# Moving the low half of the keys from VectorE to GpSimd in the window-attention pipeline, with an fp32 staging copy

A Trainium2 kernel in raw Bass, reviewed for correctness before it was run.

## The reference

~~~python
import numpy as np
import jax
import jax.numpy as jnp
def _softmax(x, axis=-1):
    return jax.nn.softmax(x, axis=axis)
def _gelu(x):
    return jax.nn.gelu(x, approximate=True)
def _silu(x):
    return jax.nn.silu(x)
def _sigmoid(x):
    return jax.nn.sigmoid(x)
def _layernorm(x, axis=-1, eps=1e-05):
    m = jnp.mean(x, axis=axis, keepdims=True)
    v = jnp.var(x, axis=axis, keepdims=True)
    return (x - m) / jnp.sqrt(v + eps)
def _scatter_add(tgt, idx, src, axis=0):
    return tgt.at[idx].add(src)
def _segment_sum(src, seg, n):
    return jax.ops.segment_sum(src, seg, n)
kernel_name = 'mk_vit_tower_cls_d1_tok_img256_r4_1a599e'
def setup_inputs(seed: int=0):
    np.random.seed(seed)
    _w = jnp.asarray
    def _rec_inputs():
        import jax
        import jax.numpy as jnp
        _rk = jax.random.key(seed)
        x = -0.000209053 + 0.999977 * jax.random.normal(jax.random.fold_in(_rk, 1), (4, 64, 56, 56), jnp.float32)
        cls_tok = 0.02 * jax.random.normal(jax.random.fold_in(_rk, 5), (1, 1, 64), jnp.float32)
        return (x, cls_tok)
    x, cls_tok = _rec_inputs()
    def _L0_tok_setup():
        import jax, jax.numpy as jnp
        import numpy as np
        B, EMB, HT, WD = (32, 64, 56, 56)
        NH, WS, SHIFTED = (8, 4, True)
        def _rel_indices(ws):
            coords = np.array([[i, j] for i in range(ws) for j in range(ws)])
            rel = coords[None, :, :] - coords[:, None, :] + ws - 1
            return jnp.asarray(rel)
        def _shift_masks(ws):
            m = np.zeros((ws * ws, ws * ws), np.float32)
            s = ws * (ws // 2)
            m[-s:, :-s] = -np.inf
            m[:-s, -s:] = -np.inf
            col = m.reshape(ws, ws, ws, ws).transpose(1, 0, 3, 2).reshape(ws * ws, ws * ws)
            return (jnp.asarray(m), jnp.asarray(col))
        key = jax.random.key(seed)
        ks = jax.random.split(key, 6)
        x = jax.random.normal(ks[0], (B, EMB, HT, WD), jnp.float32)
        s = 1.0 / np.sqrt(EMB)
        w1 = jax.random.uniform(ks[1], (3 * EMB, EMB), jnp.float32, -s, s)
        b1 = jax.random.uniform(ks[2], (3 * EMB,), jnp.float32, -s, s)
        w2 = jax.random.uniform(ks[3], (EMB, EMB), jnp.float32, -s, s)
        b2 = jax.random.uniform(ks[4], (EMB,), jnp.float32, -s, s)
        pos_emb = jax.random.normal(ks[5], (2 * WS - 1, 2 * WS - 1), jnp.float32)
        return {'x': x, 'w1': w1, 'b1': b1, 'w2': w2, 'b2': b2, 'pos_emb': pos_emb}
    _L0_tok_all = _L0_tok_setup()
    _L0_tok_in = {k: v for k, v in _L0_tok_all.items() if k in ('w1', 'b1', 'w2', 'b2', 'pos_emb')}
    del _L0_tok_all
    def _L0_attn_setup():
        import jax, jax.numpy as jnp
        import numpy as np
        C = 64
        key = jax.random.key(seed)
        ks = jax.random.split(key, 9)
        B, N = (4, 1024)
        s = 1.0 / np.sqrt(C)
        x = jax.random.normal(ks[0], (B, N, C), dtype=jnp.float32)
        g_w = jax.random.uniform(ks[1], (C, C), jnp.float32, -s, s)
        g_b = jax.random.uniform(ks[2], (C,), jnp.float32, -s, s)
        theta_w = jax.random.uniform(ks[3], (C, C), jnp.float32, -s, s)
        theta_b = jax.random.uniform(ks[4], (C,), jnp.float32, -s, s)
        phi_w = jax.random.uniform(ks[5], (C, C), jnp.float32, -s, s)
        phi_b = jax.random.uniform(ks[6], (C,), jnp.float32, -s, s)
        W_w = jax.random.uniform(ks[7], (C, C), jnp.float32, -s, s)
        W_b = jax.random.uniform(ks[8], (C,), jnp.float32, -s, s)
        return {'x': x, 'g_w': g_w, 'g_b': g_b, 'theta_w': theta_w, 'theta_b': theta_b, 'phi_w': phi_w, 'phi_b': phi_b, 'W_w': W_w, 'W_b': W_b}
    _L0_attn_all = _L0_attn_setup()
    _L0_attn_in = {k: v for k, v in _L0_attn_all.items() if k in ('g_w', 'g_b', 'theta_w', 'theta_b', 'phi_w', 'phi_b', 'W_w', 'W_b')}
    del _L0_attn_all
    def _L0_ffn_setup():
        import jax, jax.numpy as jnp
        import numpy as np
        B, S, D, H, E, K = (8, 2048, 64, 256, 8, 2)
        key = jax.random.key(seed)
        ks = jax.random.split(key, 7)
        s_in = 1.0 / np.sqrt(D)
        s_hid = 1.0 / np.sqrt(H)
        return {'x': jax.random.normal(ks[0], (B, S, D), dtype=jnp.float32), 'Wg': jax.random.uniform(ks[1], (E, D), jnp.float32, -s_in, s_in), 'bg': jax.random.uniform(ks[2], (E,), jnp.float32, -s_in, s_in), 'W1': jax.random.uniform(ks[3], (E, H, D), jnp.float32, -s_in, s_in), 'b1': jax.random.uniform(ks[4], (E, H), jnp.float32, -s_in, s_in), 'W2': jax.random.uniform(ks[5], (E, D, H), jnp.float32, -s_hid, s_hid), 'b2': jax.random.uniform(ks[6], (E, D), jnp.float32, -s_hid, s_hid)}
    _L0_ffn_all = _L0_ffn_setup()
    _L0_ffn_in = {k: v for k, v in _L0_ffn_all.items() if k in ('Wg', 'bg', 'W1', 'b1', 'W2', 'b2')}
    del _L0_ffn_all
    return {'x': x, 'cls_tok': cls_tok, 'L0_tok_w1': _L0_tok_in['w1'], 'L0_tok_b1': _L0_tok_in['b1'], 'L0_tok_w2': _L0_tok_in['w2'], 'L0_tok_b2': _L0_tok_in['b2'], 'L0_tok_pos_emb': _L0_tok_in['pos_emb'], 'L0_attn_g_w': _L0_attn_in['g_w'], 'L0_attn_g_b': _L0_attn_in['g_b'], 'L0_attn_theta_w': _L0_attn_in['theta_w'], 'L0_attn_theta_b': _L0_attn_in['theta_b'], 'L0_attn_phi_w': _L0_attn_in['phi_w'], 'L0_attn_phi_b': _L0_attn_in['phi_b'], 'L0_attn_W_w': _L0_attn_in['W_w'], 'L0_attn_W_b': _L0_attn_in['W_b'], 'L0_ffn_Wg': _L0_ffn_in['Wg'], 'L0_ffn_bg': _L0_ffn_in['bg'], 'L0_ffn_W1': _L0_ffn_in['W1'], 'L0_ffn_b1': _L0_ffn_in['b1'], 'L0_ffn_W2': _L0_ffn_in['W2'], 'L0_ffn_b2': _L0_ffn_in['b2']}
def reference(x, cls_tok, L0_tok_w1, L0_tok_b1, L0_tok_w2, L0_tok_b2, L0_tok_pos_emb, L0_attn_g_w, L0_attn_g_b, L0_attn_theta_w, L0_attn_theta_b, L0_attn_phi_w, L0_attn_phi_b, L0_attn_W_w, L0_attn_W_b, L0_ffn_Wg, L0_ffn_bg, L0_ffn_W1, L0_ffn_b1, L0_ffn_W2, L0_ffn_b2):
    import jax
    import jax.numpy as jnp
    def _L0_tok_ref(x, w1, b1, w2, b2, pos_emb):
        import jax, jax.numpy as jnp
        import numpy as np
        B, EMB, HT, WD = (32, 64, 56, 56)
        NH, WS, SHIFTED = (8, 4, True)
        def _rel_indices(ws):
            coords = np.array([[i, j] for i in range(ws) for j in range(ws)])
            rel = coords[None, :, :] - coords[:, None, :] + ws - 1
            return jnp.asarray(rel)
        def _shift_masks(ws):
            m = np.zeros((ws * ws, ws * ws), np.float32)
            s = ws * (ws // 2)
            m[-s:, :-s] = -np.inf
            m[:-s, -s:] = -np.inf
            col = m.reshape(ws, ws, ws, ws).transpose(1, 0, 3, 2).reshape(ws * ws, ws * ws)
            return (jnp.asarray(m), jnp.asarray(col))
        b, c, ht, wd = x.shape
        ws, nh = (WS, NH)
        e = c // nh
        xt = x.reshape(b, c, ht * wd).transpose(0, 2, 1)
        qkv = xt @ w1.T + b1
        qkv = qkv.reshape(b, ht, wd, c, 3)
        if SHIFTED:
            qkv = jnp.roll(qkv, (-ws // 2, -ws // 2), axis=(1, 2))
        Wh, Ww = (ht // ws, wd // ws)
        qkv = qkv.reshape(b, Wh, ws, Ww, ws, e, nh, 3)
        qkv = qkv.transpose(0, 6, 1, 3, 2, 4, 5, 7).reshape(b, nh, Wh, Ww, ws * ws, e, 3)
        Q, K, V = (qkv[..., 0], qkv[..., 1], qkv[..., 2])
        scale = jnp.sqrt(jnp.float32(c / nh))
        wei = jnp.einsum('bhijpe,bhijqe->bhijpq', Q, K) / scale
        rel = _rel_indices(ws)
        wei = wei + pos_emb[rel[..., 0], rel[..., 1]]
        if SHIFTED:
            row_mask, col_mask = _shift_masks(ws)
            wei = wei.at[:, :, -1, :].add(row_mask)
            wei = wei.at[:, :, :, -1].add(col_mask)
        attn = jax.nn.softmax(wei, axis=-1)
        out = jnp.einsum('bhijpq,bhijqe->bhijpe', attn, V)
        out = out.reshape(b, nh, Wh, Ww, ws, ws, e)
        out = out.transpose(0, 2, 4, 3, 5, 1, 6).reshape(b, ht, wd, nh * e)
        out = out.reshape(b, ht * wd, c)
        return out @ w2.T + b2
    def _L0_attn_ref(x, g_w, g_b, theta_w, theta_b, phi_w, phi_b, W_w, W_b):
        import jax, jax.numpy as jnp
        import numpy as np
        C = 64
        g_x = jnp.einsum('bnc,dc->bnd', x, g_w) + g_b
        theta_x = jnp.einsum('bnc,dc->bnd', x, theta_w) + theta_b
        phi_x = jnp.einsum('bnc,dc->bnd', x, phi_w) + phi_b
        N = x.shape[1]
        f = jnp.einsum('bic,bjc->bij', phi_x, theta_x) / N
        y = jnp.einsum('bij,bjc->bic', f, g_x)
        W_y = jnp.einsum('bnc,dc->bnd', y, W_w) + W_b
        return W_y + x
    def _L0_ffn_ref(x, Wg, bg, W1, b1, W2, b2):
        import jax, jax.numpy as jnp
        import numpy as np
        B, S, D, H, E, K = (8, 2048, 64, 256, 8, 2)
        gate_scores = jnp.einsum('bsd,ed->bse', x, Wg) + bg
        topk_scores, topk_idx = jax.lax.top_k(gate_scores, K)
        topk_probs = jax.nn.softmax(topk_scores, axis=-1)
        combine = jnp.sum(topk_probs[..., None] * jax.nn.one_hot(topk_idx, E, dtype=x.dtype), axis=-2)
        out = jnp.zeros_like(x)
        for e in range(E):
            h = jax.nn.relu(jnp.einsum('bsd,hd->bsh', x, W1[e]) + b1[e])
            y = jnp.einsum('bsh,dh->bsd', h, W2[e]) + b2[e]
            out = out + combine[..., e:e + 1] * y
        return out
    h = _L0_tok_ref(x, L0_tok_w1, L0_tok_b1, L0_tok_w2, L0_tok_b2, L0_tok_pos_emb)
    h = jnp.concatenate([jnp.broadcast_to(cls_tok, (h.shape[0], 1, h.shape[2])), h], axis=1)
    h = h + _L0_attn_ref(_layernorm(h, axis=-1), L0_attn_g_w, L0_attn_g_b, L0_attn_theta_w, L0_attn_theta_b, L0_attn_phi_w, L0_attn_phi_b, L0_attn_W_w, L0_attn_W_b)
    h = h + _L0_ffn_ref(_layernorm(h, axis=-1), L0_ffn_Wg, L0_ffn_bg, L0_ffn_W1, L0_ffn_b1, L0_ffn_W2, L0_ffn_b2)
    return h
_drawn_inputs = setup_inputs
def setup_inputs(seed=0):
    import zlib
    import numpy as np
    out = dict(_drawn_inputs(seed))
    spreads = {}
    factors = {'cls_tok': 2.684, 'L0_ffn_b1': 3.474, 'L0_ffn_b2': 2.771}
    for name, (base, spread) in spreads.items():
        noise = np.random.default_rng([zlib.crc32(name.encode()), seed]).standard_normal(out[name].shape)
        drawn = base * np.exp(spread * noise) if base else spread * noise
        out[name] = jnp.asarray(drawn.astype(out[name].dtype))
    for name, factor in factors.items():
        out[name] = (out[name] * factor).astype(out[name].dtype)
    return out
~~~

## The kernel before

This version passed the check below.

Parts that the change does not touch are left out, as marked.

~~~python
from contextlib import ExitStack
import numpy as np
import concourse.bass as bass
from concourse import mybir
P = 128
F32 = mybir.dt.float32
F16 = mybir.dt.float16
ALU = mybir.AluOpType
ACT = mybir.ActivationFunctionType
AX = mybir.AxisListType.X
B, C, HT, WD = 4, 64, 56, 56
WS, NH, HE = 4, 8, 8
WIN = WS * WS
WROW = WD // WS
TOK = HT * WD
SEQ = TOK + 1
NW = 2 * WROW
NP = NW // 2
AT = NW * WIN
AB = B * (HT // WS) // 2
ABB = AB // B
T = 512
NT = T // P
NB = TOK // T
TAIL = TOK - NB * T
TW = TAIL + 1
E, HID = 8, 256
NM = HID // P
G1 = B * NB
CH = E * NM
LAG = 3
EPS = 1e-5
SCALE = 1.0 / float(np.sqrt(np.float32(C / NH)))
MASKED = -1e30
TINY = 1e-37
def swin_linattn_moe(nc, x, first, tables, late, ident, cls, f1, fb1, f2, fb2, out):
    ctx = ExitStack()
    with ctx:
        def sb(name, shape, dt=F32):
            return ctx.enter_context(nc.sbuf_tensor(name, shape, dt))
        def sem(name):
            return ctx.enter_context(nc.semaphore(name))
# ... lines 43 to 45 left out
        wst = sb("first_consts", [P, first.shape[1]])
        wq_f, wk_f, wv_f, w2_f, _, bias_q, bias_k, head_m, pair_m, bias_v, b2_bc = \
            places(wst, [P, P, C, C, E, 1, 1, NH, 2, P, C])
        wpk_h = sb("weights_h", [P, 3 * P + E], F16)
# ... lines 50 to 67 left out
        img = sb("img", [P, 2 * HT, WD])
        xs = [sb(f"xs{i}", [P, AT], F16) for i in range(4)]
        xrep = sb("xrep", [P, NP, 4, 2 * WIN], F16)
        k_h, k_l = sb("k_h", [P, AT], F16), sb("k_l", [P, AT], F16)
        q_s = sb("q_s", [P, AT], F16)
        spread_buf = sb("spread_buf", [P, 4, NW * P], F16)
        qx = [spread_buf[:, i, :].rearrange("p (w h q) -> p w h q", h=NH, q=WIN) for i in range(2)]
        sc = [sb(f"sc{i}", [P, AT]) for i in range(2)]
        smax, ssum, srec = ([sb(f"{n}{i}", [P, NW]) for i in range(2)] for n in ("smax", "ssum", "srec"))
        prt = sb("prt", [P, AT])
        pt = sb("pt", [P, 2, AT], F16)
        pt_h, pt_l = pt[:, 0, :], pt[:, 1, :]
        px = [sb(f"px{i}", [P, 2, NP, 2, 2, WIN], F16) for i in range(2)]
# ... lines 81 to 89 left out
        pad = sb("pad", [P, 1])
        ln_m = [sb(f"ln_m{i}", [P, NT, 2]) for i in range(2)]
        ln_v = [sb(f"ln_v{i}", [P, NT]) for i in range(2)]
        ln_r = [sb(f"ln_r{i}", [P, NT]) for i in range(2)]
        ln_n = [sb(f"ln_n{i}", [P, NT, C]) for i in range(2)]
        gcol = sb("gcol", [P, B, C + 1])
        grow = sb("grow", [1, B, C + 1])
        def by_batch(buf, rows):
            return buf[0:rows, 0:B * C].rearrange("p (b c) -> p b c", c=C)
        gright, t1, ft = by_batch(sc[0], P), by_batch(sc[1], C + 1), by_batch(prt, C)
        fw, mp_f = by_batch(sc[0], C), by_batch(sc[1], P)
        mp_h, mp_l = sb("mp_h", [P, B, C], F16), sb("mp_l", [P, B, C], F16)
        cvec = sb("cvec", [P, B, C])
        h2 = [sb(f"h2{i}", [P, NT, C]) for i in range(2)]
        xa = [sb(f"xa{i}", [P, T], F16) for i in range(2)]
        xb = [sb(f"xb{i}", [P, T], F16) for i in range(2)]
        gs = sb("gs", [P, NT, E])
        gcmp = sb("gcmp", [P, NT, E * E])
        gcnt, gmx, gex = sb("gcnt", [P, NT * E]), sb("gmx", [P, NT]), sb("gex", [P, NT, E])
        gsum, grec = sb("gsum", [P, NT]), sb("grec", [P, NT])
        comb = [sb(f"comb{i}", [P, NT, E]) for i in range(2)]
        hh = [sb(f"hh{i}", [P, NM, T], F16) for i in range(2)]
        hl = [sb(f"hl{i}", [P, NM, T], F16) for i in range(2)]
        ye = [sb(f"ye{i}", [P, NT, C]) for i in range(2)]
        yc = sb("yc", [P, NT, C])
        acc = [sb(f"acc{i}", [P, NT, C]) for i in range(2)]
        flat = img[:, :, :].rearrange("p a b -> p (a b)")
        w1_f = flat[:, 0:E * HID]
        f2_f = flat[:, E * HID:E * HID + E * NM * C]
        fb1_f = flat[C:P, HT * WD:HT * WD + E * HID]
        fb2_f = flat[:, HT * WD + E * HID:HT * WD + E * HID + E * C]
        ps = ctx.enter_context(nc.psum_tensor("ps", [P, 8 * 512], F32))
        def bank(i, n=1):
            return ps[:, 512 * i:512 * (i + n)]
        ps_q, ps_k, ps_v = bank(0)[:, 0:AT], bank(1)[:, 0:AT], bank(2, 2)
        ps_s = [bank(4)[:, 0:AT], bank(5)[:, 0:AT]]
        ps_o = [bank(6)[:, 0:AT], bank(7)[:, 0:AT]]
        ps_h = [bank(0), bank(1)]
        ps_g = [bank(4 + b)[:, 0:P + 1] for b in range(B)]
        ps_ye = [bank(4), bank(5)]
        ps_t2 = bank(6).bitcast(F16)[:, 0:NT * P]
        ps_y, ps_gate = bank(7)[:, 0:NT * C], bank(6)[:, NT * C:NT * C + NT * E]
        ACT_HEADS = 5
        def ps_t1(u):
            return bank(2 + u).bitcast(F16)[:, 0:NT * P]
        def z_src(e, m, n):
            return bank(2 * (e % 2) + m)[:, 0:n]
# ... lines 137 to 144 left out
        def o_src(u, ip):
            return ps_o[u][:, ip * AT // 2:(ip + 1) * AT // 2].rearrange("p (j a b) -> p j a b", a=WS, b=WS)
        def o_dst(buf, g, ip):
            return buf[:, bass.ds(g * AT + ip * AT // 2, AT // 2)].rearrange("p (a j b) -> p j a b", a=WS, b=WS)
        names = ("consts tables late vx_zero img_top img w_hi split xs_ready xs_lo xrep_ready k_hi k_lo q_hi q_lo qx_dve qx_act "
                 "qk_done v_done s_done o_done v_hi v_lo sc_ready max_ready shift_ready exp_ready sum_ready rec_ready "
                 "norm_ready pt_ready pt_hi pt_lo px_ready o_hi o_lo sbias zeros "
                 "h_done h_ready lstats lmean lveps lrstd lnorm lhi llo t_done t_copied g_done "
                 "mA mB dstep y_done y_ready cadd xT_ready xa_ready xb_ready gate_done gate_ready gdiff gmax gahead gshift gcount gsel gtotal grec comb_ready mp_hi cls_in kept vb_done vb_ready gexp "
                 "z_done h_hi h_lo e_done ye_ready yc_ready acc_ready stored0 stored1 fw_load fw_stage fw_hi fw_lo acc_init").split()
        S = {n: sem(n) for n in names}
# ... lines 156 to 164 left out
        TOP = 4 * WS
# ... lines 166 to 179 left out
        IMG = 8 * 16
        def attn_steps(stages, loop):
            depth = max(lag for _, lag in stages)
            lead = 8
# ... lines 184 to 198 left out
        def _(sp):
# ... lines 200 to 220 left out
            for b in range(B):
                with sp.Fori(0, NB // 2) as i:
                    for u in range(2):
                        r = i * 2 + u
# ... lines 225 to 241 left out
        def ln_epsilon(dve, m, u, w, nt):
            dve.wait_ge(S["lmean"], m)
            nc.vector.tensor_scalar(ln_v[u][0:w, 0:nt], ln_m[u][0:w, 0:nt, 1], EPS, None, ALU.add).then_inc(S["lveps"], 1)
        def ln_rstd(pool, m, u, w, nt):
            pool.wait_ge(S["lveps"], m)
            nc.gpsimd.tensor_tensor(ln_r[u][0:w, 0:nt], ln_v[u][0:w, 0:nt], half_neg[0:w, 0:nt],
                                    ALU.pow).then_inc(S["lrstd"], 1)
        def ln_normalise(dve, src, m, u, w, nt):
            dve.wait_ge(S["lrstd"], m)
            for t in range(nt):
                ins = nc.vector.tensor_scalar(ln_n[u][0:w, t, :], src[:, t, :], ln_m[u][0:w, t, 0:1],
                                              ln_r[u][0:w, t:t + 1], ALU.subtract, ALU.mult)
            ins.then_inc(S["lnorm"], 1)
        def ln_high(act, m, u, w, nt):
            act.wait_ge(S["lnorm"], m)
            nc.scalar.activation(xt[u][0:w, 0:nt, 0:C], ln_n[u][0:w, 0:nt, :], ACT.Copy).then_inc(S["lhi"], 1)
        def ln_low(pool, m, u, w, nt):
            pool.wait_ge(S["lhi"], m)
            nc.gpsimd.tensor_tensor(xt[u][0:w, 0:nt, C:P], ln_n[u][0:w, 0:nt, :], xt[u][0:w, 0:nt, 0:C],
                                    ALU.subtract).then_inc(S["llo"], 1)
        def blocks_of(engine, stages):
            shape = lambda r: (TW, B) if isinstance(r, int) and r == G1 else (P, NT)
# ... lines 264 to 268 left out
            for s in range(4):
                step(s, s % 2)
            with engine.Fori(2, G1 // 2) as i:
                for u in range(2):
                    step(i * 2 + u, u)
            for s in range(G1, G1 + 5):
                step(s, s % 2)
        CONST, MIX, MIXED, STATS, MOMENTS, EPSILON, RSTD, NORMAL, HIGH, LOW, TURN, COLUMNS, GATE = \
            -12, -9, -8, -7, -6, -5, -4, 3, 5, 5, 8, 9, 11
        GSCORES, COMPARE, AHEAD, COUNT, GEXP, SELECT, TOTAL, WEIGH = 13, 13, 14, 15, 17, 17, 18, 18
        MB = 7
        def mix_out(i, rows):
            return bank(i)[0:rows, 0:B * C].rearrange("p (b c) -> p b c", c=C)
        def expert_blocks(engine, prep, body):
# ... lines 283 to 299 left out
            for u in range(2):
                one(u, u, full)
            with engine.Fori(1, G1 // 2 - 1) as i:
                for u in range(2):
                    one(i * 2 + u, u, full)
# ... lines 305 to 314 left out
        class Chain:
# ... lines 316 to 319 left out
            def do(self, ins):
# ... lines 321 to 323 left out
                self.eng.wait_ge(S[self.name], self.r * self.per + self.n)
        @block.gpsimd
        def _(pool):
            zeros = Step(pool, "zeros")
# ... lines 328 to 331 left out
            for dst, value in fills:
                zeros.do(nc.gpsimd.memset(dst, value))
                zeros.done()
            def take_tokens(g, u):
                if isinstance(g, int) and g < 2:
                    pool.wait_ge(S["img_top"], 4 * 16)
# ... lines 338 to 341 left out
                    pool.wait_ge(S["qk_done"], g - 3)
                def rows(p0, ip):
                    return img[p0:P, bass.ds(g % (2 * ABB) * (2 * WS) + ip * WS, WS), :]\
                        .rearrange("c a (j b) -> c j a b", b=WS)
                def dst(p0, ip):
                    return xs[u][p0:P, ip * AT // 2:(ip + 1) * AT // 2]\
                        .rearrange("c (j a b) -> c j a b", a=WS, b=WS)
                for ip in range(2):
                    nc.gpsimd.tensor_copy(dst(0, ip), rows(0, ip)).then_inc(S["xs_ready"], 1)
                pool.wait_ge(S["xs_ready"], g * 2 + 2)
                for ip in range(2):
                    nc.gpsimd.tensor_tensor(dst(C, ip), rows(C, ip), dst(C, ip), ALU.subtract).then_inc(S["xs_lo"], 1)
                pool.wait_ge(S["xs_lo"], g * 2 + 2)
            def shift(g, u):
                pool.wait_ge(S["max_ready"], g + 1)
                s3 = sc[u % 2][:, :].rearrange("p (w k) -> p w k", k=WIN)
                nc.gpsimd.tensor_tensor(s3, s3, smax[u % 2][:, :, None].broadcast_to([P, NW, WIN]),
                                        ALU.subtract).then_inc(S["shift_ready"], 1)
            def normalise(g, u):
                pool.wait_ge(S["rec_ready"], g + 1)
                s3 = sc[u % 2][:, :].rearrange("p (w k) -> p w k", k=WIN)
                nc.gpsimd.tensor_tensor(s3, s3, srec[u % 2][:, :, None].broadcast_to([P, NW, WIN]),
                                        ALU.mult).then_inc(S["norm_ready"], 1)
            def low_part(g, u):
                pool.wait_ge(S["pt_hi"], g + 1)
                if past(g, 1):
                    pool.wait_ge(S["px_ready"], g)
                nc.gpsimd.tensor_tensor(pt_l, prt[:, :], pt_h, ALU.subtract).then_inc(S["pt_lo"], 1)
            attn_steps([(low_part, 5), (normalise, 4), (shift, 3), (take_tokens, 0)], pool.Fori)
            blocks_of(pool, [(lambda r, u, w, nt: ln_rstd(pool, r + 1, u, w, nt), 1),
                             (lambda r, u, w, nt: ln_low(pool, r + 1, u, w, nt), 2)])
            pool.wait_ge(S["fw_hi"], 4)
            nc.gpsimd.tensor_tensor(w1_l[0:C, :], w1_f[0:C, :], w1_h[0:C, :], ALU.subtract).then_inc(S["fw_lo"], 1)
            nc.gpsimd.tensor_tensor(f2_l[:, :, :].rearrange("p a c -> p (a c)"), f2_f,
                                    f2_h[:, :, :].rearrange("p a c -> p (a c)"), ALU.subtract).then_inc(S["fw_lo"], 1)
            pool.wait_ge(S["kept"], G1 + 1)
            pool.wait_ge(S["fw_lo"], 4)
            pool.wait_ge(S["mB"], MB)
            def constant(r, u, w, nt):
                if w == P:
                    rows = res[:, bass.ds(r * NT, NT), :]
                    row = cvec[:, bass.ds(r // NB, 1), :].broadcast_to([P, NT, C])
                    nc.gpsimd.tensor_tensor(rows, rows, row, ALU.add).then_inc(S["cadd"], 1)
                else:
                    nc.gpsimd.tensor_tensor(res_t[0:w, :, :], res_t[0:w, :, :], cvec[0:w, :, :],
                                            ALU.add).then_inc(S["cadd"], 1)
            def rstd(r, u, w, nt):
                ln_rstd(pool, r + (G1 + 2), u, w, nt)
            def low(r, u, w, nt):
                ln_low(pool, r + (G1 + 2), u, w, nt)
            def combine(r, u, w, nt, e):
                k = r * E + e
                pool.wait_ge(S["ye_ready"], k + 1)
                if e == 0:
                    pool.wait_ge(S["comb_ready"], r + 1)
                if past(k, 1):
                    pool.wait_ge(S["acc_ready"], k)
                nc.gpsimd.tensor_tensor(yc[0:w, 0:nt, :], ye[e % 2][0:w, 0:nt, :],
                                        comb[u][0:w, 0:nt, e:e + 1].broadcast_to([w, nt, C]), ALU.mult).then_inc(S["yc_ready"], 1)
                pool.wait_ge(S["yc_ready"], k + 1)
                if e == 0 and past(r, 2):
                    pool.wait_ge(S[f"stored{u}"], r // 2 * 16)
                first = h2[u][0:w, 0:nt, :] if e == 0 else acc[u][0:w, 0:nt, :]
                nc.gpsimd.tensor_tensor(acc[u][0:w, 0:nt, :], first, yc[0:w, 0:nt, :], ALU.add).then_inc(S["acc_ready"], 1)
            def chunk(c, *block):
                done = behind(c, *block)
                if done and done[1] == NM - 1:
                    combine(*done[2:], done[0])
            expert_blocks(pool, [(CONST, constant), (RSTD, rstd), (LOW, low)], chunk)
        @block.scalar
        def _(act):
            act.wait_ge(S["consts"], 16)
            act.wait_ge(S["vx_zero"], 2)
            act.wait_ge(S["split"], 1)
            def k_high(g, u):
                act.wait_ge(S["qk_done"], g + 1)
                if past(g, 1):
                    act.wait_ge(S["s_done"], g)
                nc.scalar.activation(k_h[:, :], ps_k, ACT.Identity, bias=bias_k[:, :]).then_inc(S["k_hi"], 1)
                if past(g, 1):
                    act.wait_ge(S["qx_dve"], g)
                nc.scalar.activation(q_s[:, :], ps_q, ACT.Identity, bias=bias_q[:, :]).then_inc(S["q_hi"], 1)
            def spread(g, u):
                act.wait_ge(S["q_lo"], g + 1)
                if past(g, 2):
                    act.wait_ge(S["s_done"], g - 1)
                q3 = q_s[:, :].rearrange("p (w q) -> p w q", q=WIN)
                for h in range(ACT_HEADS):
                    ins = nc.scalar.activation(qx[u % 2][:, :, h, :], q3, ACT.Copy, scale=head_m[:, h:h + 1])
                ins.then_inc(S["qx_act"], 1)
            def v_high(g, u):
                act.wait_ge(S["v_done"], g + 1)
                if past(g, 2):
                    act.wait_ge(S["o_done"], g - 1)
                for hp in range(4):
                    nc.scalar.activation(v_diag(u % 2, hp, 0), v_src(hp), ACT.Copy).then_inc(S["v_hi"], 1)
            def exp(g, u):
                act.wait_ge(S["shift_ready"], g + 1)
                nc.scalar.activation(sc[u % 2][:, :], sc[u % 2][:, :], ACT.Exp).then_inc(S["exp_ready"], 1)
            def p_high(g, u):
                act.wait_ge(S["pt_ready"], g + 1)
                if past(g, 1):
                    act.wait_ge(S["px_ready"], g)
                nc.scalar.activation(pt_h, prt[:, :], ACT.Copy).then_inc(S["pt_hi"], 1)
            def o_high(g, u):
                act.wait_ge(S["o_done"], g + 1)
                for ip in range(2):
                    nc.scalar.activation(o_dst(o_h, g, ip), o_src(u % 2, ip), ACT.Copy).then_inc(S["o_hi"], 1)
            attn_steps([(p_high, 5), (k_high, 2), (v_high, 5), (spread, 2), (exp, 3), (o_high, 6)], act.Fori)
            act.wait_ge(S["fw_load"], 4 * 16)
            for dst, src in ((w1_h[:, :], w1_f), (w1_l[C:P, :], fb1_f), (f2_h[:, :, :].rearrange("p a c -> p (a c)"), f2_f),
                             (fb2_sb[:, :], fb2_f)):
                nc.scalar.activation(dst, src, ACT.Copy).then_inc(S["fw_hi"], 1)
            def keep(r, u, w, nt):
                act.wait_ge(S["h_ready"], r + 1)
                if w == P:
                    ins = nc.scalar.activation(res[:, bass.ds(r * NT, NT), :], h2[u][:, :, :], ACT.Copy)
                else:
                    ins = nc.scalar.activation(res_t[0:TAIL, :, :], h2[u][0:TAIL, :, :], ACT.Copy)
                ins.then_inc(S["kept"], 1)
            def high1(r, u, w, nt):
                if past(r, 2):
                    act.wait_ge(S["g_done"], r - 1)
                ln_high(act, r + 1, u, w, nt)
            def turned1(r, u, w, nt):
                act.wait_ge(S["t_done"], r + 1)
                src = ps_t1(u)
                if w == P:
                    ins = nc.scalar.activation(x1t[:, bass.ds(r, 1), :].rearrange("p a b -> p (a b)"), src, ACT.Copy)
                else:
                    ins = nc.scalar.activation(x1t_t[:, 0:B * TW].rearrange("p (t n) -> p t n", n=TW),
                                               src.rearrange("p (t n) -> p t n", n=P)[:, :, 0:TW], ACT.Copy)
# ... lines 474 to 491 left out
            def chunk(c, r, u, w, nt):
                e, m, n = c // NM, c % NM, w * nt
                if e < E:
                    act.wait_ge(S["z_done"], r * CH + (c + 1))
                    nc.scalar.activation(hh[e % 2][:, m, 0:n], z_src(e, m, n), ACT.Relu).then_inc(S["h_hi"], 1)
                done = behind(c, r, u, w, nt)
                if done and done[1] == NM - 1:
# ... lines 499 to 506 left out
        def _(dve):
# ... lines 508 to 512 left out
            dve.wait_ge(S["w_hi"], 1)
            nc.vector.tensor_tensor(wpk_l[:, 0:nf], wst[:, 0:nf], wpk_h[:, 0:nf], ALU.subtract).then_inc(S["split"], 1)
            nc.vector.memset(grow[:, :, C:C + 1], float(SEQ)).then_inc(S["sbias"], 1)
            dve.wait_ge(S["tables"], 16)
            nc.vector.tensor_tensor(score_bias, score_bias, pos_sb[:, None, :].broadcast_to([P, 3 * WROW, WIN]),
                                    ALU.add).then_inc(S["sbias"], 1)
            dve.wait_ge(S["sbias"], 2)
            dve.wait_ge(S["vx_zero"], 2)
            dve.wait_ge(S["vb_done"], 1)
            nc.vector.tensor_tensor(b2_bc[:, :], bank(7)[:, 0:C], b2_bc[:, :], ALU.add).then_inc(S["vb_ready"], 1)
            def scores(g, u):
                dve.wait_ge(S["s_done"], g + 1)
                if past(g, 2):
                    dve.wait_ge(S["pt_ready"], g - 1)
                last = g % ABB // (ABB - 1) * WROW
                nc.vector.scalar_tensor_tensor(
                    sc[u % 2][:, :].rearrange("p (w k) -> p w k", k=WIN), ps_s[u % 2].rearrange("p (w k) -> p w k", k=WIN),
                    SCALE, score_bias[:, bass.ds(last, NW), :], ALU.mult, ALU.add).then_inc(S["sc_ready"], 1)
            def maxima(g, u):
                dve.wait_ge(S["sc_ready"], g + 1)
                nc.vector.reduce_max(smax[u % 2][:, :], sc[u % 2][:, :].rearrange("p (w k) -> p w k", k=WIN), AX)\
                    .then_inc(S["max_ready"], 1)
            def replicate(g, u):
                dve.wait_ge(S["xs_lo"], g * 2 + 2)
                if past(g, 1):
                    dve.wait_ge(S["v_done"], g)
                nc.vector.tensor_copy(xrep[:, :, :, :], xs[u][:, :].rearrange("p (a b) -> p a b", b=2 * WIN)
                                      [:, :, None, :].broadcast_to([P, NP, 4, 2 * WIN])).then_inc(S["xrep_ready"], 1)
            def v_low(g, u):
                for hp in range(4):
                    dve.wait_ge(S["v_hi"], g * 4 + (hp + 1))
                    ins = nc.vector.tensor_tensor(v_diag(u % 2, hp, 1), v_src(hp), v_diag(u % 2, hp, 0), ALU.subtract)
                ins.then_inc(S["v_lo"], 1)
            def sums(g, u):
                dve.wait_ge(S["exp_ready"], g + 1)
                nc.vector.reduce_sum(ssum[u % 2][:, :], sc[u % 2][:, :].rearrange("p (w k) -> p w k", k=WIN), AX)\
                    .then_inc(S["sum_ready"], 1)
            def reciprocals(g, u):
                dve.wait_ge(S["sum_ready"], g + 1)
                nc.vector.reciprocal(srec[u % 2][:, :], ssum[u % 2][:, :]).then_inc(S["rec_ready"], 1)
            def qk_low(g, u):
                dve.wait_ge(S["k_hi"], g + 1)
                nc.vector.scalar_tensor_tensor(k_l[:, :], ps_k, bias_k[:, :], k_h[:, :], ALU.add,
                                               ALU.subtract).then_inc(S["k_lo"], 1)
                dve.wait_ge(S["q_hi"], g + 1)
                nc.vector.scalar_tensor_tensor(q_s[C:P, :], ps_q[C:P], bias_q[C:P, :], q_s[C:P, :], ALU.add,
                                               ALU.subtract).then_inc(S["q_lo"], 1)
            def spread(g, u):
                dve.wait_ge(S["q_lo"], g + 1)
                if past(g, 2):
                    dve.wait_ge(S["s_done"], g - 1)
                q3 = q_s[:, :].rearrange("p (w q) -> p w q", q=WIN)
                for h in range(ACT_HEADS, NH):
                    ins = nc.vector.tensor_scalar(qx[u % 2][:, :, h, :], q3, head_m[:, h:h + 1], None, ALU.mult)
                ins.then_inc(S["qx_dve"], 1)
            def turn(g, u):
                dve.wait_ge(S["norm_ready"], g + 1)
                if past(g, 1):
                    dve.wait_ge(S["pt_lo"], g)
                nc.vector.transpose(prt[:, :], sc[u % 2][:, :]).then_inc(S["pt_ready"], 1)
            def o_low(g, u):
                dve.wait_ge(S["o_hi"], g * 2 + 2)
                for ip in range(2):
                    nc.vector.tensor_tensor(o_dst(o_l, g, ip), o_src(u % 2, ip), o_dst(o_h, g, ip),
                                            ALU.subtract).then_inc(S["o_lo"], 1)
            def pairs(g, u):
                dve.wait_ge(S["pt_lo"], g + 1)
                dve.wait_ge(S["pt_hi"], g + 1)
                if past(g, 2):
                    dve.wait_ge(S["o_done"], g - 1)
                for w in range(2):
                    ins = nc.vector.tensor_scalar(px[u % 2][:, :, :, :, w, :].rearrange("p l n a q -> p (l n a) q"),
                                                  pt[:, :, :].rearrange("p l (n q) -> p (l n) q", q=WIN),
                                                  pair_m[:, w:w + 1], None, ALU.mult)
                ins.then_inc(S["px_ready"], 1)
            attn_steps([(sums, 4), (scores, 3), (reciprocals, 4), (maxima, 3), (qk_low, 2), (pairs, 5),
                        (replicate, 4), (spread, 2), (v_low, 5), (turn, 4), (o_low, 6)], dve.Fori)
            dve.wait_ge(S["vb_ready"], 1)
            dve.wait_ge(S["late"], 3 * 16)
            def ln1(r, u, w, nt):
                dve.wait_ge(S["h_done"], r + 1)
                if past(r, 2):
                    dve.wait_ge(S["kept"], r - 1)
                    dve.wait_ge(S["lnorm"], r - 1)
                n = min(w, P if w == P else TAIL)
                src = ps_h[u][0:n, 0:nt * C].rearrange("p (t c) -> p t c", c=C)
                rows = h2[u][0:w, 0:nt, :]
                if w != P:
                    nc.vector.tensor_copy(rows[n:w], res_t[n:w, :, :]).then_inc(S["cls_in"], 1)
                    dve.wait_ge(S["cls_in"], 1)
                nc.vector.tensor_tensor(rows[0:n], src, b2_bc[0:n, None, :].broadcast_to([n, nt, C]),
                                        ALU.add).then_inc(S["h_ready"], 1)
            def stats1(r, u, w, nt):
                dve.wait_ge(S["h_ready"], r + 1)
                ln_stats(dve, h2[u][0:w, 0:nt, :], u, w, nt)
            def moments1(r, u, w, nt):
                ln_moments(dve, r + 1, u, w, nt)
            def epsilon1(r, u, w, nt):
                ln_epsilon(dve, r + 1, u, w, nt)
# ... lines 612 to 616 left out
            dve.wait_ge(S["fw_hi"], 4)
            nc.vector.tensor_tensor(w1_l[96:97, :], fb1_f[32:33, :], w1_l[96:97, :], ALU.subtract).then_inc(S["fw_lo"], 1)
            nc.vector.tensor_tensor(fb2_sb[32:33, :], fb2_f[32:33, :], fb2_sb[32:33, :], ALU.subtract).then_inc(S["fw_lo"], 1)
            mix = Chain(dve, "dstep", 3)
            mix.start(0)
# ... lines 622 to 624 left out
            nc.vector.tensor_copy(gcol[:, :, C:C + 1], grams[:, :, P:P + 1])
            nc.vector.tensor_tensor(gcol[:, :, 0:C], grams[:, :, 0:C], gright, ALU.add).then_inc(S["mB"], 1)
            for n, (dst, src) in enumerate(((grow[:, :, 0:C], mix_out(0, 1)), (t1, mix_out(1, C + 1)),
                                            (ft, mix_out(0, C)), (fw, mix_out(1, C)))):
# ... lines 629 to 633 left out
            dve.wait_ge(S["mA"], 5)
            mix.do(nc.vector.tensor_tensor(mp_f, mix_out(0, P), id2[:, None, :].broadcast_to([P, B, C]), ALU.add))
            mix.do(nc.vector.tensor_copy(mp_h[:, :, :], mp_f))
            nc.vector.tensor_tensor(mp_l[:, :, :], mp_f, mp_h[:, :, :], ALU.subtract).then_inc(S["mB"], 1)
            nc.vector.tensor_tensor(cvec[:, :, :], mix_out(1, P), wb_bc[:, None, :].broadcast_to([P, B, C]),
                                    ALU.add).then_inc(S["mB"], 1)
            def mixed(r, u, w, nt):
                dve.wait_ge(S["y_done"], r + 1)
# ... lines 642 to 645 left out
                rows = res[:, bass.ds(r * NT, NT), :] if w == P else res_t[0:w, 0:nt, :]
                nc.vector.tensor_tensor(h2[u][0:w, 0:nt, :], src, rows, ALU.add).then_inc(S["y_ready"], 1)
            def stats(r, u, w, nt):
                dve.wait_ge(S["y_ready"], r + 1)
# ... lines 650 to 657 left out
            def gate_scores(r, u, w, nt):
                dve.wait_ge(S["gate_done"], r + 1)
                nc.vector.tensor_tensor(gs[0:w, 0:nt, :], ps_gate[0:w, 0:nt * E].rearrange("p (t e) -> p t e", e=E),
                                        bg_bc[0:w, None, :].broadcast_to([w, nt, E]), ALU.add).then_inc(S["gate_ready"], 1)
            def compare(r, u, w, nt):
                g3 = gs[0:w, 0:nt, :]
# ... lines 664 to 666 left out
                nc.vector.tensor_tensor(gcmp[0:w, 0:nt, :].rearrange("p t (e j) -> p t e j", j=E), other, own,
                                        ALU.subtract).then_inc(S["gdiff"], 1)
                nc.vector.reduce_max(gmx[0:w, 0:nt], g3, AX).then_inc(S["gmax"], 1)
            def ahead(r, u, w, nt):
                dve.wait_ge(S["gmax"], r + 1)
                nc.vector.tensor_tensor(gex[0:w, 0:nt, :], gs[0:w, 0:nt, :], gmx[0:w, 0:nt, None].broadcast_to([w, nt, E]),
                                        ALU.subtract).then_inc(S["gshift"], 1)
                dve.wait_ge(S["gdiff"], r + 1)
                nc.vector.tensor_tensor(gcmp[0:w, 0:nt, :], gcmp[0:w, 0:nt, :],
# ... lines 676 to 692 left out
                dve.wait_ge(S["grec"], r + 1)
                if past(r, 2):
                    dve.wait_ge(S["yc_ready"], (r - 1) * E)
                nc.vector.tensor_tensor(comb[u][0:w, 0:nt, :], gex[0:w, 0:nt, :],
                                        grec[0:w, 0:nt, None].broadcast_to([w, nt, E]), ALU.mult).then_inc(S["comb_ready"], 1)
            def chunk(c, r, u, w, nt):
                e, m, n = c // NM, c % NM, w * nt
                if e < E:
                    dve.wait_ge(S["h_hi"], r * CH + (c + 1))
                    nc.vector.scalar_tensor_tensor(hl[e % 2][:, m, 0:n], z_src(e, m, n), 0.0, hh[e % 2][:, m, 0:n],
                                                   ALU.max, ALU.subtract).then_inc(S["h_lo"], 1)
            expert_blocks(dve, [(MIXED, mixed), (STATS, stats), (MOMENTS, moments), (EPSILON, epsilon), (NORMAL, normal),
                                (GSCORES, gate_scores), (COMPARE, compare), (AHEAD, ahead), (COUNT, count), (SELECT, select),
                                (TOTAL, total), (WEIGH, weigh)], chunk)
        @block.tensor
        def _(pe):
            pe.wait_ge(S["split"], 1)
            pe.wait_ge(S["zeros"], 13)
            nc.tensor.matmul(bank(7)[:, 0:C], bias_v[:, :], w2_f, start=True, stop=True).then_inc(S["vb_done"], 1)
            def qk(g, u):
                pe.wait_ge(S["xs_lo"], g * 2 + 2)
                if past(g, 1):
                    pe.wait_ge(S["q_lo"], g)
                nc.tensor.matmul(ps_k, wk_h, xs[u][:, :], start=True, stop=False)
                nc.tensor.matmul(ps_k, wk_l, xs[u][:, :], start=False, stop=True)
                nc.tensor.matmul(ps_q, wq_h, xs[u][:, :], start=True, stop=False)
                nc.tensor.matmul(ps_q, wq_l, xs[u][:, :], start=False, stop=True).then_inc(S["qk_done"], 1)
            def v(g, u):
                pe.wait_ge(S["xrep_ready"], g + 1)
                if past(g, 1):
                    pe.wait_ge(S["v_lo"], g)
                for n in range(NP):
                    toks = xrep[:, n, :, :].rearrange("p a b -> p (a b)")
                    nc.tensor.matmul(ps_v[:, n * C:n * C + C], toks, wv_h, start=True, stop=False)
                    ins = nc.tensor.matmul(ps_v[:, n * C:n * C + C], toks, wv_l, start=False, stop=True)
                ins.then_inc(S["v_done"], 1)
            def s(g, u):
                pe.wait_ge(S["qx_dve"], g + 1)
                pe.wait_ge(S["qx_act"], g + 1)
                pe.wait_ge(S["k_lo"], g + 1)
                if past(g, 2):
                    pe.wait_ge(S["sc_ready"], g - 1)
                for w in range(NW):
                    q = qx[u % 2][:, w, :, :].rearrange("p h q -> p (h q)")
                    cols = slice(w * WIN, (w + 1) * WIN)
                    nc.tensor.matmul(ps_s[u % 2][:, cols], q, k_h[:, cols], start=True, stop=False)
                    ins = nc.tensor.matmul(ps_s[u % 2][:, cols], q, k_l[:, cols], start=False, stop=True)
                ins.then_inc(S["s_done"], 1)
            def av(g, u):
                pe.wait_ge(S["px_ready"], g + 1)
# ... lines 743 to 754 left out
                ins.then_inc(S["o_done"], 1)
            attn_steps([(qk, 2), (s, 3), (v, 5), (av, 6)], pe.Fori)
            pe.wait_ge(S["o_lo"], 2 * AB)
            pe.wait_ge(S["o_hi"], 2 * AB)
# ... lines 759 to 787 left out
            for b in range(B):
                if b == 0:
                    for u in range(2):
                        project(u + 3, 1 - u, P, NT)
                        turn_gram(u, u, P, NT, b)
                with pe.Fori(int(b == 0), NB // 2 - 2 * (b == B - 1)) as i:
                    for u in range(2):
                        r = i * 2 + (b * NB + u)
# ... lines 796 to 864 left out
            def output(f, m, r, u, w, nt):
# ... lines 866 to 873 left out
                for t in range(nt):
                    dst = ps_ye[f % 2][:, t * C:(t + 1) * C]
                    hi = hh[f % 2][:, m, t * w:t * w + P]
                    lo = hl[f % 2][:, m, t * w:t * w + P]
                    nc.tensor.matmul(dst, hi, f2_h[:, f * NM + m, :], start=False, stop=False, skip_group_check=True)
# ... lines 879 to 893 left out
def kernel(**inputs):
# ... lines 895 to 921 left out
    arrays = {
        "x": v["x"],
        "first": np.concatenate([
            np.tile(w1[:, 0].T, (2, 2)), np.tile(w1[:, 1].T, (2, 2)), np.tile(w1[v_of, 2].T, (2, 1)),
            np.tile(v["L0_tok_w2"].T[o_of], (2, 1)), np.tile(v["L0_ffn_Wg"].T, (2, 1)),
            np.tile(b1[:, 0:1], (2, 1)), np.tile(b1[:, 1:2], (2, 1)),
# ... lines 928 to 931 left out
        "tables": np.concatenate([np.tile(masks.reshape(WIN, -1), (NH, 1)),
                                  np.tile(v["L0_tok_pos_emb"][rel[..., 0], rel[..., 1]], (NH, 1))], 1),
        "late": np.concatenate([
            np.tile(np.eye(C, dtype=np.float32), (2, 1)), np.tile(v["L0_attn_g_w"].T, (2, 1)), rows(v["L0_attn_W_b"]),
            rows(v["L0_ffn_bg"]), rows(np.where(chan % E < chan // E, -TINY, 0.0).astype(np.float32)),
            filled(np.concatenate([v["L0_attn_theta_w"].T, v["L0_attn_theta_b"].reshape(1, C)])),
            filled(np.tile(v["L0_attn_phi_w"], (1, 2))), filled(np.broadcast_to(v["L0_attn_phi_b"][:, None], (C, P))),
# ... lines 939 to 941 left out
        "f1": np.tile(v["L0_ffn_W1"].transpose(2, 0, 1).reshape(C, E * HID), (2, 1)),
# ... lines 943 to 948 left out
    args = {n[3:]: nc.dram_tensor(n, a.shape, mybir.dt.from_np(a.dtype), kind="ExternalInput").ap()
            for n, a in arrays.items()}
    out = nc.dram_tensor("out_dram", (B * SEQ, C), F32, kind="ExternalOutput").ap()
# ... lines 952 to 955 left out
~~~

## The change

The split-precision keys need `k_l = (ps_k + bias) - k_h`, which VectorE computed straight from PSUM. GpSimd cannot read PSUM, so ScalarE now also writes an fp32 copy of the biased keys to SBUF, and GpSimd subtracts `k_h` from it. The copy alternates between two views of the `hh` buffers, which are idle until the expert phase, so it takes no new SBUF. The query half runs first on ScalarE, so VectorE can start `q_low` while ScalarE evacuates the keys.

~~~diff
--- before.py
+++ after.py
@@ -109,8 +109,9 @@
         gsum, grec = sb("gsum", [P, NT]), sb("grec", [P, NT])
         comb = [sb(f"comb{i}", [P, NT, E]) for i in range(2)]
         hh = [sb(f"hh{i}", [P, NM, T], F16) for i in range(2)]
         hl = [sb(f"hl{i}", [P, NM, T], F16) for i in range(2)]
+        k_f = [t[:, :, :].rearrange("p a b -> p (a b)").bitcast(F32)[:, 0:AT] for t in hh]
         ye = [sb(f"ye{i}", [P, NT, C]) for i in range(2)]
         yc = sb("yc", [P, NT, C])
         acc = [sb(f"acc{i}", [P, NT, C]) for i in range(2)]
         flat = img[:, :, :].rearrange("p a b -> p (a b)")
@@ -361,14 +362,19 @@
                 pool.wait_ge(S["rec_ready"], g + 1)
                 s3 = sc[u % 2][:, :].rearrange("p (w k) -> p w k", k=WIN)
                 nc.gpsimd.tensor_tensor(s3, s3, srec[u % 2][:, :, None].broadcast_to([P, NW, WIN]),
                                         ALU.mult).then_inc(S["norm_ready"], 1)
+            def k_low(g, u):
+                pool.wait_ge(S["k_hi"], g + 1)
+                if past(g, 1):
+                    pool.wait_ge(S["s_done"], g)
+                nc.gpsimd.tensor_tensor(k_l[:, :], k_f[u % 2], k_h[:, :], ALU.subtract).then_inc(S["k_lo"], 1)
             def low_part(g, u):
                 pool.wait_ge(S["pt_hi"], g + 1)
                 if past(g, 1):
                     pool.wait_ge(S["px_ready"], g)
                 nc.gpsimd.tensor_tensor(pt_l, prt[:, :], pt_h, ALU.subtract).then_inc(S["pt_lo"], 1)
-            attn_steps([(low_part, 5), (normalise, 4), (shift, 3), (take_tokens, 0)], pool.Fori)
+            attn_steps([(low_part, 5), (normalise, 4), (shift, 3), (k_low, 2), (take_tokens, 0)], pool.Fori)
             blocks_of(pool, [(lambda r, u, w, nt: ln_rstd(pool, r + 1, u, w, nt), 1),
                              (lambda r, u, w, nt: ln_low(pool, r + 1, u, w, nt), 2)])
             pool.wait_ge(S["fw_hi"], 4)
             nc.gpsimd.tensor_tensor(w1_l[0:C, :], w1_f[0:C, :], w1_h[0:C, :], ALU.subtract).then_inc(S["fw_lo"], 1)
@@ -412,16 +418,20 @@
         def _(act):
             act.wait_ge(S["consts"], 16)
             act.wait_ge(S["vx_zero"], 2)
             act.wait_ge(S["split"], 1)
-            def k_high(g, u):
+            def q_high(g, u):
                 act.wait_ge(S["qk_done"], g + 1)
-                if past(g, 1):
-                    act.wait_ge(S["s_done"], g)
-                nc.scalar.activation(k_h[:, :], ps_k, ACT.Identity, bias=bias_k[:, :]).then_inc(S["k_hi"], 1)
                 if past(g, 1):
                     act.wait_ge(S["qx_dve"], g)
                 nc.scalar.activation(q_s[:, :], ps_q, ACT.Identity, bias=bias_q[:, :]).then_inc(S["q_hi"], 1)
+            def k_high(g, u):
+                if past(g, 1):
+                    act.wait_ge(S["s_done"], g)
+                nc.scalar.activation(k_h[:, :], ps_k, ACT.Identity, bias=bias_k[:, :])
+                if past(g, 2):
+                    act.wait_ge(S["k_lo"], g - 1)
+                nc.scalar.activation(k_f[u % 2], ps_k, ACT.Identity, bias=bias_k[:, :]).then_inc(S["k_hi"], 1)
             def spread(g, u):
                 act.wait_ge(S["q_lo"], g + 1)
                 if past(g, 2):
                     act.wait_ge(S["s_done"], g - 1)
@@ -446,9 +456,9 @@
             def o_high(g, u):
                 act.wait_ge(S["o_done"], g + 1)
                 for ip in range(2):
                     nc.scalar.activation(o_dst(o_h, g, ip), o_src(u % 2, ip), ACT.Copy).then_inc(S["o_hi"], 1)
-            attn_steps([(p_high, 5), (k_high, 2), (v_high, 5), (spread, 2), (exp, 3), (o_high, 6)], act.Fori)
+            attn_steps([(p_high, 5), (q_high, 2), (k_high, 2), (v_high, 5), (spread, 2), (exp, 3), (o_high, 6)], act.Fori)
             act.wait_ge(S["fw_load"], 4 * 16)
             for dst, src in ((w1_h[:, :], w1_f), (w1_l[C:P, :], fb1_f), (f2_h[:, :, :].rearrange("p a c -> p (a c)"), f2_f),
                              (fb2_sb[:, :], fb2_f)):
                 nc.scalar.activation(dst, src, ACT.Copy).then_inc(S["fw_hi"], 1)
@@ -549,12 +559,9 @@
                     .then_inc(S["sum_ready"], 1)
             def reciprocals(g, u):
                 dve.wait_ge(S["sum_ready"], g + 1)
                 nc.vector.reciprocal(srec[u % 2][:, :], ssum[u % 2][:, :]).then_inc(S["rec_ready"], 1)
-            def qk_low(g, u):
-                dve.wait_ge(S["k_hi"], g + 1)
-                nc.vector.scalar_tensor_tensor(k_l[:, :], ps_k, bias_k[:, :], k_h[:, :], ALU.add,
-                                               ALU.subtract).then_inc(S["k_lo"], 1)
+            def q_low(g, u):
                 dve.wait_ge(S["q_hi"], g + 1)
                 nc.vector.scalar_tensor_tensor(q_s[C:P, :], ps_q[C:P], bias_q[C:P, :], q_s[C:P, :], ALU.add,
                                                ALU.subtract).then_inc(S["q_lo"], 1)
             def spread(g, u):
@@ -584,9 +591,9 @@
                     ins = nc.vector.tensor_scalar(px[u % 2][:, :, :, :, w, :].rearrange("p l n a q -> p (l n a) q"),
                                                   pt[:, :, :].rearrange("p l (n q) -> p (l n) q", q=WIN),
                                                   pair_m[:, w:w + 1], None, ALU.mult)
                 ins.then_inc(S["px_ready"], 1)
-            attn_steps([(sums, 4), (scores, 3), (reciprocals, 4), (maxima, 3), (qk_low, 2), (pairs, 5),
+            attn_steps([(sums, 4), (scores, 3), (reciprocals, 4), (maxima, 3), (q_low, 2), (pairs, 5),
                         (replicate, 4), (spread, 2), (v_low, 5), (turn, 4), (o_low, 6)], dve.Fori)
             dve.wait_ge(S["vb_ready"], 1)
             dve.wait_ge(S["late"], 3 * 16)
             def ln1(r, u, w, nt):
@@ -712,8 +719,9 @@
             def qk(g, u):
                 pe.wait_ge(S["xs_lo"], g * 2 + 2)
                 if past(g, 1):
                     pe.wait_ge(S["q_lo"], g)
+                    pe.wait_ge(S["k_hi"], g)
                 nc.tensor.matmul(ps_k, wk_h, xs[u][:, :], start=True, stop=False)
                 nc.tensor.matmul(ps_k, wk_l, xs[u][:, :], start=False, stop=True)
                 nc.tensor.matmul(ps_q, wq_h, xs[u][:, :], start=True, stop=False)
                 nc.tensor.matmul(ps_q, wq_l, xs[u][:, :], start=False, stop=True).then_inc(S["qk_done"], 1)
~~~

## The check

The check is the build for the chip, then a run in the instruction-level simulator with its race detector on. The run must end, and the outputs must be finite and agree with the reference within bounds. The ways it can end:

A. it passes
B. a data race: two accesses to the same memory (SBUF, PSUM or DRAM) that nothing orders, a PSUM bank conflict among them
C. a semaphore race: a wait that different increments can meet, or an increment or clear that is not ordered with a wait and can change what the wait sees
D. deadlock or hang: instructions wait on each other for ever, whether the build finds the cycle, the simulator stops, or the run times out
E. NaN or inf turns up in an output or on the way
F. wrong values: finite, but they differ from the reference by more than the check allows
G. a read of memory that was never written or still holds another tile's data, or an access out of bounds
H. the build refuses the kernel: no space, an operand or instruction that the hardware rules do not allow, or a check of the builder such as low-precision accumulation
I. the chip stops the program with an error

## The review, before the run

The step order is read as step s running stage(s - lag) in list order. The body of `attn_steps` is hidden, but the untouched stages already depend on that order.

**`ps_k` (bank 1).** PE writes it and only ScalarE now reads it, twice. `q_low` no longer implies that the key reads are done, so `qk` needs its own guard. It has one: `pe.wait_ge(S["k_hi"], g)`. `k_hi` is attached to the second read, and ScalarE is strict FIFO, so both reads are covered. The existing `spread` also increments only on its last activation. `k_high` lost its `qk_done` wait, but `q_high` with the same g and lag 2 precedes it on that engine.

**`ps_q` (bank 0).** ScalarE reads it, then VectorE reads it after `q_hi`. PE rewrites it after `q_lo` reaches g. While VectorE reads bank 0, ScalarE may read bank 1. The Trainium skill's PSUM page places collisions per bank and quadrant, so this pair is safe. Later use of banks 0 and 1 as `ps_h` follows PE's waits for `2 * AB` on `o_lo` and `o_hi`. Both counts come after the last key and query reads in engine order.

**`k_h`.** ScalarE rewrites it at g after `s_done >= g`. That means s(g-1) has finished, and s(g-1) itself waited for `k_lo >= g`. Both the PE reader and the new GpSimd reader are therefore ordered.

**`k_l`.** GpSimd writes it after `s_done >= g`, and PE reads it after `k_lo >= g+1`. The same wait orders PE's read of `k_h` through `k_hi`.

**`k_f`.** There are two slots. ScalarE writes trip g after `k_lo >= g-1`, so k_low(g-2), the last reader of that slot, is done. Parity follows `u % 2`, as with `sc`.

**Counts.** AB is 28. `k_hi`, `k_lo`, `q_hi` and `q_lo` each have one producer, which increments once per trip and ends at 28. The largest wait is g+1 = 28. The `past` guards match the offsets.

**Deadlock, step s:**
- PE needs only results from step s-1 or earlier, among them k_high(s-3), q_low(s-3), k_low(s-3) and the spreads of s-3.
- ScalarE's p_high, q_high and k_high then need PE at step s and earlier steps; k_high's `k_lo` wait is for k_low(s-4).
- VectorE's scores and maxima need PE, and q_low needs q_high.
- GpSimd's low_part needs p_high, normalise needs reciprocals, shift needs maxima, and k_low needs k_high and s(s-3).
- ScalarE's spread needs q_low, and exp needs shift; both are then available.

No edge returns to an earlier position. k_low delays take_tokens(s), but PE needs those tokens only at step s+2.

**Aliasing of `hh`.** Each buffer is 2 × 512 fp16 = 2048 bytes per partition, or 512 fp32; AT = 28 × 16 = 448 fits. The expert phase writes `hh` by ScalarE Relu, long after PE consumed `k_lo` = 28. The early full blocks write all 512 columns of both m slices. The tail writes 4 × 65 = 260 columns and reads up to 195 + 128 = 323, but what lies there is left by full blocks, not by `k_f`. No fp32 bit pattern is read as fp16.

**Operands and numerics.** GpSimd sees only SBUF, as the skill's GPSIMD page requires. fp32 minus fp16 into fp16 has the same form as `low_part`. `k_f` is the same fp32 sum that VectorE formed, so `k_l` is unchanged in meaning. VectorE's remaining op keeps partitions C:P for all its inputs.

**Least trust.** `.bitcast(F32)` on the fp16 view of `hh`. Visible code only narrows, as in `bank(6).bitcast(F16)`. Here 1024 contiguous fp16 elements at offset 0 halve evenly, so a general bitcast should accept it. A hidden alias of `hh` during attention is the other residue, and no visible line makes one.

A 87%, B 4%, C 1%, D 2%, E 1%, F 1%, G 1%, H 3%, I 0%

Forecast: A.

## The result

The version failed with a data race.

~~~text
RaceCondition: Single-core race (core 0)
WRITE(q_s) without proper synchronization with prior op READ(q_s) which is Activation instruction #8, but this WRITE is only synchronized with Activation instructions through #3.
Prior Instruction I-1191 : ACT Activation out=[dt.float16@spread_buf_set+64:[[14336, 128], [128, 28], [1, 16]]] in=[dt.float16@q_s_set:[[448, 128], [1, 448]], 0, dt.float32@first_consts_set+398:[[596, 128], [1, 1]], 0] func=ActivationFunctionType.Copy  update:S[qx_act]++1
Current Instruction I-1194 : ACT Activation wait:S[qx_dve]>=1 out=[dt.float16@q_s_set:[[448, 128], [1, 448]]] in=[dt.float32@ps_set:[[4096, 128], [1, 448]], dt.float32@first_consts_set+392:[[596, 128], [1, 1]], 1, 0] func=ActivationFunctionType.Identity  update:S[q_hi]++1
~~~

## The repair

A later version passed the same check. Against the failing version:

~~~diff
--- before.py
+++ after.py
@@ -417,18 +417,19 @@
         @block.scalar
         def _(act):
             act.wait_ge(S["consts"], 16)
             act.wait_ge(S["vx_zero"], 2)
             act.wait_ge(S["split"], 1)
             def q_high(g, u):
                 act.wait_ge(S["qk_done"], g + 1)
                 if past(g, 1):
                     act.wait_ge(S["qx_dve"], g)
+                    act.wait_ge(S["qx_act"], g)
                 nc.scalar.activation(q_s[:, :], ps_q, ACT.Identity, bias=bias_q[:, :]).then_inc(S["q_hi"], 1)
             def k_high(g, u):
                 if past(g, 1):
                     act.wait_ge(S["s_done"], g)
                 nc.scalar.activation(k_h[:, :], ps_k, ACT.Identity, bias=bias_k[:, :])
                 if past(g, 2):
                     act.wait_ge(S["k_lo"], g - 1)
                 nc.scalar.activation(k_f[u % 2], ps_k, ACT.Identity, bias=bias_k[:, :]).then_inc(S["k_hi"], 1)
             def spread(g, u):
~~~

## Why

The conflict is in `q_s`. On ScalarE, `spread` reads it for heads 0 to 4, and `q_high` of the next trip overwrites it.

**Which trips.** The prior instruction writes `spread_buf` at offset 64. With 16 elements per head that is head 4 of slot 0, the last of the five `ACT_HEADS`, and it carries `S[qx_act]++1`. The current instruction waits for `S[qx_dve]>=1`, and `act.wait_ge(S["qx_dve"], g)` gives g = 1. So spread(0) meets q_high(1).

**Why the count stops at #3.** Counting activations from one in the visible order, with nothing earlier on ScalarE, gives:

- q_high(0) is #1.
- The two writes of k_high(0) are #2 and #3.
- The five heads of spread(0) are #4 to #8.

This fits the message's "#8". Two semaphores reach q_high(1):

- `qx_dve >= 1` comes from VectorE's spread, which waited for `q_lo`. q_low had waited for `q_hi`, so this route leads back to #1.
- `qk_done >= 2` comes from qk(1), which now holds `pe.wait_ge(S["k_hi"], g)`. `k_hi` is attached to #3.

Neither leads to #8. `qx_dve` speaks only for VectorE's heads 5 to 7. On PE, qk(1) with lag 2 is issued before s(0) with lag 3 in the same step, so `qk_done` does not imply s(0), the stage that waits for `qx_act`.

**What the old order supplied.** The old `k_high` waited for `s_done >= g` before writing `k_h`, and wrote `q_s` further down. The second wait of s, `pe.wait_ge(S["qx_act"], g + 1)`, makes s(g-1) wait for `qx_act` to reach g. The `s_done` wait placed for `k_h` therefore also brought ScalarE's own spread back to ScalarE through PE. Splitting out `q_high` and putting it first left `s_done` behind in `k_high`. By the same waits the gap exists at every trip from g = 1 on; the tool reported only the first.

**The repair.** One line, `act.wait_ge(S["qx_act"], g)` before the `q_s` write, removes the race. At g = 1 it waits for the increment on #8 itself. It is a real completion wait on the reads, so it orders the accesses, and it does not merely hide them from the checker. It cannot close a cycle: spread(g-1) stands before q_high(g) in ScalarE's own order, and needs nothing from q_high(g). It asks for less than `s_done`, so `q_high` need not wait for the scores matmuls.

Putting `k_high` back in front of `q_high`, with `qk_done` waited first, should also order it, at the price of the earlier query. That is not run.

**Not involved.** The `k_f` views of `hh` and their bitcast, GpSimd's `k_low`, the `k_lo` waits and the `qk` guard on `k_hi` are not shown in the repair's diff as changed, and the repaired version passed with them. The guard only explains why the checker's knowledge reached #3 and not #1.

**Not settled.** The body of `attn_steps` is left out, so the step order is inferred from the stage lists; the instruction count agrees with it. No run shows wrong values.

## On a chip

Nothing shown settles whether a chip would suffer. The Trainium skill's VectorE page measures stale data for an unsynchronised same-engine read after write, but this is a write after read on ScalarE, whose queue the skill calls strict FIFO, so the old reads start first. Harm looks unlikely by inference, yet the ScalarE page says back-to-back ACTIVATEs overlap, and no page shows that this order is safe.

## The review in hindsight

The review goes through `ps_k`, `ps_q`, `k_h`, `k_l`, `k_f` and `hh`, but has no entry for `q_s`, the destination of the stage that moved. Its `ps_q` paragraph stops at the source: "ScalarE reads it, then VectorE reads it after `q_hi`." It does not ask whether the write into `q_s` was still guarded.

It came near with "`k_high` lost its `qk_done` wait, but `q_high` with the same g and lag 2 precedes it on that engine." It asked what `k_high` had lost by the split and did not ask the same of `q_high`, which lost `act.wait_ge(S["s_done"], g)`.

The readers of `q_s` are `q_low`, which rewrites its upper half in place, and both `spread` stages. VectorE's `spread` waits for `q_lo` and ends in `qx_dve`, ScalarE's ends in `qx_act`. Of these last two, `q_high` waits only for the first, and the one visible wait for `qx_act` is in `s` on PE. Following that to `s_done`, and seeing `s_done` now below the `q_s` write, would have shown the gap before any run.

The points it did check on the key path, including the bitcast it trusted least, stood unchanged in the version that passed.

## What to carry to other kernels

When a stage is split or reordered, list every wait that used to stand before each write and ask what each one covered, directly and through other engines; a wait placed for one buffer may have been the only guard of another. Check the destination buffer of a moved instruction as well as its source, and for each reading engine name the wait, direct or through another engine, that shows its reads have finished. Include readers on the writer's own engine: the race detector did not accept ScalarE program order as ordering a write after an earlier read.
